# A change to a kernel

A Trainium2 kernel in Tile. Each change is traced through the code before it is run; then its result is given, and at the end why.

## The kernel

This version passes the check below.

~~~python
from contextlib import ExitStack
import numpy as np
import concourse.bass as bass
import concourse.tile as tile
from concourse import mybir
from concourse._compat import with_exitstack
F32 = mybir.dt.float32
U8 = mybir.dt.uint8
AF = mybir.ActivationFunctionType
ALU = mybir.AluOpType
AX = mybir.AxisListType
PSUM = bass.MemoryType.PSUM
P = 128
NT, FT = 8, 16
DI, DS, DC = 32, 16, 4
NQ = 4
NJ = DI * DS // P
DJ = DI // NJ
NG = 4
CG = P // NG
WIN = 8
ROWS = 4
NS = ROWS * P
BAND = 8
GN_EPS = 1e-5
BN_EPS = 1e-5
LN_MIN = 2.0**-6
def _constants(H):
    parts = {}
    neg = np.zeros((NJ, NQ, DJ, NQ, P), np.float32)
    red = np.zeros((P, NQ, NQ, DJ), np.float32)
    gsum = np.zeros((2, NQ, DS, 2, NJ, NQ, DJ), np.float32)
    for q in range(NQ):
        for e in range(DJ):
            neg[:, q, e, q, _state(e)] = -1.0
            red[_state(e), q, q, e] = 1.0
        for g in range(2):
            gsum[g, q, :, g, :, q, :] = 1.0
    parts["neg"] = neg.reshape(P, -1)
    parts["red"] = red.reshape(P, -1)
    parts["gsum"] = gsum.reshape(P, -1)
    parts["group"] = np.kron(np.eye(NG), np.full((CG, CG), 1.0 / CG)).astype(np.float32)
    parts["ident"] = np.eye(P, dtype=np.float32)
    parts["neghalf"] = np.full((P, CG), -0.5, np.float32)
    return _packed(parts)
def _state(e):
    return np.arange(DS) + P - DS if e == DJ - 1 else np.arange(DS) * (DJ - 1) + e
def _bilinear(n):
    m = n // WIN
    at = np.arange(n, dtype=np.float32) * np.float32((m - 1) / (n - 1))
    i0 = np.clip(np.floor(at).astype(np.int32), 0, m - 2)
    return i0, (at - i0.astype(np.float32)).astype(np.float32)
def _segments(n):
    i0, _ = _bilinear(n)
    return [(k, int(np.argmax(i0 == k)), int(np.argmax(i0 == k) + (i0 == k).sum())) for k in range(n // WIN - 1)]
def _upsampling(H):
    iy, fy = _bilinear(H)
    ix, fx = _bilinear(P)
    wx = np.zeros((P // WIN, P), np.float32)
    wx[ix, np.arange(P)] = 1.0 - fx
    wx[ix + 1, np.arange(P)] += fx
    up = np.zeros((2, 4, P // WIN, H // WIN, ROWS, P), np.float32)
    for h in range(H):
        y0, r = divmod(h, WIN)
        for y, f in ((iy[h], 1.0 - fy[h]), (iy[h] + 1, fy[h])):
            if f != 0:
                up[r // ROWS, y - y0 + 1, :, y0, r % ROWS] = f * wx
    return up.reshape(P, -1)
def _packed(parts):
    cols, at = {}, 0
    for name, a in parts.items():
        cols[name] = (at, at + a.shape[1])
        at += a.shape[1]
    return np.ascontiguousarray(np.concatenate(list(parts.values()), axis=1)), cols
def _mamba_layout(w):
    f32 = np.float32
    win, wcv, wx = w["in_proj_w"], w["conv1d_w"], w["x_proj_w"]
    def half(a):
        a = a.reshape(*a.shape[:-2], 2, NQ, NJ, DJ)
        return np.ascontiguousarray(np.swapaxes(a, -3, -2)).reshape(*a.shape[:-4], 2 * P)
    pin = np.zeros((P, NT, DI), f32)
    pcv = np.zeros((P, NT, DI), f32)
    pz = np.zeros((P, NT, DI), f32)
    for t in range(NT):
        pz[t * FT : (t + 1) * FT, t, :] = win[DI:, :].T
        for k in range(DC):
            s = t - (DC - 1) + k
            if s >= 0:
                pin[s * FT : (s + 1) * FT, t, :] = win[:DI, :].T
                pcv[s * FT : (s + 1) * FT, t, :] = wcv[:, 0, k][None, :]
    pdt1 = np.zeros((NJ, NQ, DJ, NJ, NQ, DJ), f32)
    pdt2 = np.zeros((NJ, NQ, DJ, NJ, NQ, DJ), f32)
    pb = np.zeros((NJ, NQ, DJ, NQ, DS), f32)
    pc = np.zeros((NJ, NQ, DJ, NQ, DS), f32)
    alog = np.zeros((NJ, NQ, DJ, NQ, P), f32)
    po = np.zeros((P, NT, DI), f32)
    by_d = wx.reshape(-1, NJ, DJ)
    for q in range(NQ):
        pdt1[:, q, :, :, q, :] = by_d[0][:, :, None, None]
        pdt2[:, q, :, :, q, :] = w["dt_proj_w"][:, 0].reshape(NJ, DJ)[None, None, :, :]
        pb[:, q, :, q, :] = by_d[1 : 1 + DS].transpose(1, 2, 0)
        pc[:, q, :, q, :] = by_d[1 + DS :].transpose(1, 2, 0)
        for e in range(DJ):
            alog[:, q, e, q, _state(e)] = w["A_log"].reshape(NJ, DJ, DS)[:, e, :]
    for t in range(NT):
        po[t * FT : (t + 1) * FT, t, :] = w["out_proj_w"]
    one = np.ones((NT, 1), f32)
    fold, fcols = _packed({"in": half(pin), "cv": half(pcv), "dt1": pdt1.reshape(P, P), "dt2": pdt2.reshape(P, P)})
    keep, kcols = _packed(
        {
            "z": half(pz),
            "xb": pb.reshape(P, -1),
            "xcm": pc.reshape(P, -1),
            "d": half(one * w["D"][None, :])[:P, None],
            "out": half(po).reshape(P, 2, P).transpose(2, 1, 0).reshape(P, -1),
            "conv_b": w["conv_b"][:, None],
            "conv1d_b": half(one * w["conv1d_b"][None, :])[:P, None],
            "dt_b": half(one * w["dt_proj_b"][None, :])[:P, None],
            "gn_w": w["gn_w"][:, None],
            "gn_b": w["gn_b"][:, None],
        }
    )
    return (
        {"conv": _conv_layout(w["conv_w"]), "fold": fold, "alog": alog.reshape(P, -1), "keep": keep},
        {"fold": fcols, "keep": kcols},
    )
def _conv_layout(w):
    return np.ascontiguousarray(w.transpose(1, 2, 3, 0).reshape(P, 9 * P))
def _load_band(nc, pool, src, r0, rows, H):
    xb = pool.tile([P, rows + 2, P + 2], F32, tag="band", name="band")
    lo, hi = max(r0 - 1, 0), min(r0 + rows + 1, H)
    nc.gpsimd.memset(xb[:, :, 0 : P + 2 : P + 1], 0.0)
    if lo == r0:
        nc.gpsimd.memset(xb[:, 0, :], 0.0)
    if hi == r0 + rows:
        nc.gpsimd.memset(xb[:, rows + 1, :], 0.0)
    nc.sync.dma_start(out=xb[:, lo - r0 + 1 : hi - r0 + 1, 1 : P + 1], in_=src[:, lo:hi, :])
    return xb
def _rstd(nc, pool, var, eps, tag):
    v = pool.tile([P, 1], F32, tag=tag + "v", name="rstd_v")
    r = pool.tile([P, 1], F32, tag=tag + "r", name="rstd_r")
    t = pool.tile([P, 1], F32, tag=tag + "t", name="rstd_t")
    nc.vector.tensor_scalar_add(v, var, eps)
    nc.scalar.activation(t, v, AF.Sqrt)
    nc.vector.reciprocal(r, t)
    nc.vector.tensor_tensor(t, r, r, ALU.mult)
    nc.vector.tensor_tensor(t, t, v, ALU.mult)
    nc.vector.tensor_scalar(t, t, -0.5, 1.5, ALU.mult, ALU.add)
    nc.vector.tensor_tensor(r, r, t, ALU.mult)
    return r
def _affine(nc, pool, mean, rstd, gamma, beta, tag):
    s = pool.tile([P, 1], F32, tag=tag + "s", name="aff_s")
    t = pool.tile([P, 1], F32, tag=tag + "b", name="aff_t")
    nc.vector.tensor_tensor(s, rstd, gamma, ALU.mult)
    nc.vector.tensor_tensor(t, mean, s, ALU.mult)
    nc.vector.tensor_tensor(t, beta, t, ALU.subtract)
    return s, t
def _layer_weights(nc, pool, dram, cols, con):
    kc = cols["keep"]
    conv = pool.tile([P, 9, P], F32, tag="conv", name="conv")
    nc.sync.dma_start(out=conv.rearrange("p a b -> p (a b)"), in_=dram["conv"])
    fold = pool.tile([P, cols["fold"]["dt2"][1]], F32, tag="fold", name="fold")
    nc.sync.dma_start(out=fold, in_=dram["fold"])
    keep = pool.tile([P, kc["gn_b"][1]], F32, tag="keep", name="keep")
    nc.sync.dma_start(out=keep, in_=dram["keep"])
    rep = pool.tile([P, NQ, P], F32, tag="rep", name="rep")
    nc.sync.dma_start(out=rep.rearrange("p a b -> p (a b)"), in_=dram["alog"])
    def f(name):
        a, b = cols["fold"][name]
        return fold[:, a:b]
    def k(name):
        a, b = kc[name]
        return keep[:, a:b]
    w_in = pool.tile([P, 2, P], F32, tag="w_in", name="w_in")
    nc.vector.tensor_tensor(w_in.rearrange("p a b -> p (a b)"), f("in"), f("cv"), ALU.mult)
    w_dt = pool.tile([P, P], F32, tag="w_dt", name="w_dt")
    nc.vector.tensor_tensor(w_dt, f("dt1"), f("dt2"), ALU.mult)
    flat = rep.rearrange("p a b -> p (a b)")
    nc.scalar.activation(flat, flat, AF.Exp)
    nc.vector.tensor_tensor(flat, flat, con["neg"], ALU.mult)
    return {
        "conv": conv,
        "in": w_in,
        "z": k("z").rearrange("p (a b) -> p a b", a=2),
        "dt": w_dt,
        "rep": rep,
        "xb": k("xb"),
        "xcm": k("xcm"),
        "d": k("d"),
        "out": k("out").rearrange("p (a b) -> p a b", a=2),
        "conv_b": k("conv_b"),
        "conv1d_b": k("conv1d_b"),
        "dt_b": k("dt_b"),
        "gn_w": k("gn_w"),
        "gn_b": k("gn_b"),
    }
SPAN = NT - 1
BAND_AT = -22.0
CONV_AT = (-12.75, -12.7, -11.6, -11.5, -11.35, -11.25, -11.2, -11.05, -10.85)
TURN_AT = -10.5
IN_AT = (-10.0, -9.75, -9.65, -9.05)
SILU_AT = -8.52
BC_AT = (-8.25, -7.45)
DT_AT = (-7.85, -6.7)
SOFTPLUS_AT = -5.62
PROD_AT = -6.85
OWN_AT = (-6.3, -5.8)
U_AT, OWN_U_AT = -5.0, -4.3
STORE_AT = -4.15
LOAD_AT, INJECT_AT = -3.7, -1.8
REP_AT = -1.2
SUM_AT = 0.35
D_AT = (1.25, 4.2)
V_AT = (3.79, 7.39)
OUT_AT, STATS_AT, KEEP_AT = 7.9, 12.5, 13.85
def _mamba(tc, src, w, con, dst, scratch, stats, H):
    nc = tc.nc
    ctx = ExitStack()
    bandp = ctx.enter_context(tc.tile_pool(name="bandp", bufs=2))
    seq = ctx.enter_context(tc.tile_pool(name="seq", bufs=2))
    tmp = ctx.enter_context(tc.tile_pool(name="tmp", bufs=2))
    st = ctx.enter_context(tc.tile_pool(name="st", bufs=1))
    ps_set = ctx.enter_context(tc.tile_pool(name="ps_set", bufs=3, space=PSUM))
    ps_y = ctx.enter_context(tc.tile_pool(name="ps_y", bufs=1, space=PSUM))
    ps_one = ctx.enter_context(tc.tile_pool(name="ps_one", bufs=1, space=PSUM))
    red = con["red"].rearrange("p (q d) -> p q d", q=NQ)
    gsum = con["gsum"].rearrange("p (g d) -> p g d", g=2)
    ntile = H // ROWS
    live = {}
    bands = {}
    def one():
        return ps_one.tile([P, NS], F32, tag="one", name="one")
    def band(k):
        b, r0 = divmod(k * ROWS, H)
        bands[k * ROWS // BAND] = _load_band(nc, bandp, src[b], r0, BAND, H)
    def conv(k, tap):
        if tap == 0:
            live[k] = {"py": one(), "band": bands[k * ROWS // BAND]}
        xb, py = live[k]["band"], live[k]["py"]
        r = (k * ROWS) % BAND
        kh, kw = divmod(tap, 3)
        nc.tensor.matmul(
            py.rearrange("p (r w) -> p r w", r=ROWS),
            lhsT=w["conv"][:, tap, :],
            rhs=xb[:, r + kh : r + kh + ROWS, kw : kw + P],
            start=(tap == 0),
            stop=(tap == 8),
        )
        if tap == 8:
            yc = live[k]["yc"] = tmp.tile([P, NS], F32, tag="yc", name="yc")
            nc.scalar.activation(yc, py, AF.Identity, bias=w["conv_b"])
    def turn(k):
        s = live[k]
        p = one()
        for r in range(ROWS):
            nc.tensor.transpose(p[:, r * P : (r + 1) * P], s["yc"][:, r * P : (r + 1) * P], con["ident"])
        s["y"] = tmp.tile([P, NS], F32, tag="y", name="y")
        nc.scalar.copy(s["y"], p)
    def project(k, i, g):
        s = live[k]
        if (i, g) == (0, 0):
            s["xc"] = seq.tile([P, 2, NS], F32, tag="xc", name="xc")
            s["zs"] = seq.tile([P, 2, NS], F32, tag="zs", name="zs", bufs=3)
        p = one()
        nc.tensor.matmul(p, lhsT=w[("in", "z")[i]][:, g, :], rhs=s["y"], start=True, stop=True)
        if i == 0:
            nc.scalar.activation(s["xc"][:, g, :], p, AF.Identity, bias=w["conv1d_b"])
        else:
            nc.scalar.copy(s["zs"][:, g, :], p)
    def silu(k):
        for name in ("xc", "zs"):
            nc.scalar.activation(live[k][name], live[k][name], AF.Silu)
    def step(k, g):
        s = live[k]
        if g == 0:
            s["dt"] = seq.tile([P, 2, NS], F32, tag="dt", name="dt")
        p = one()
        nc.tensor.matmul(p, lhsT=w["dt"], rhs=s["xc"][:, g, :], start=True, stop=True)
        nc.scalar.activation(s["dt"][:, g, :], p, AF.Identity, bias=w["dt_b"])
    def softplus(k):
        nc.scalar.activation(live[k]["dt"], live[k]["dt"], AF.Softplus)
    def scaled(k):
        s = live[k]
        u = s["u"] = seq.tile([P, 2, NS], F32, tag="u", name="u")
        nc.gpsimd.tensor_tensor(u, s["dt"], s["xc"], ALU.mult)
    def store(k):
        s = live[k]
        su = s["su"] = scratch.tile([NT, DJ, NJ, NS], F32, tag="su", name="su")
        for g in range(2):
            for j in range(NJ):
                nc.sync.dma_start(
                    out=su[g * NQ : (g + 1) * NQ, :, j, :].rearrange("q e s -> (q e) s"),
                    in_=s["u"][j * NQ * DJ : (j + 1) * NQ * DJ, g, :],
                )
        sb = s["sb"] = scratch.tile([NT - 1, DS, 2, NS], F32, tag="sb", name="sb")
        for i, at in enumerate((0, DS)):
            nc.sync.dma_start(
                out=sb[:, :, i].rearrange("t n s -> (t n) s"), in_=s["bc"][at : at + P - DS, i, :]
            )
    def inout(k, i):
        s = live[k]
        if i == 0:
            s["bc"] = tmp.tile([P, 2, NS], F32, tag="bc", name="bc")
        p = one()
        for g in range(2):
            nc.tensor.matmul(
                p[g * NQ * DS : (g + 1) * NQ * DS, :],
                lhsT=w[("xb", "xcm")[i]],
                rhs=s["xc"][:, g, :],
                start=True,
                stop=True,
            )
        nc.scalar.copy(s["bc"][:, i, :], p)
    def product(k):
        s = live[k]
        s["prod"] = tmp.tile([P, NS], F32, tag="prod", name="prod")
        nc.gpsimd.tensor_tensor(s["prod"], s["bc"][:, 0, :], s["bc"][:, 1, :], ALU.mult)
    def own(k, g):
        s = live[k]
        if g == 0:
            s["t1"] = seq.tile([P, 2, NS], F32, tag="t1", name="t1")
        p = one()
        nc.tensor.matmul(p, lhsT=gsum[:, g, :], rhs=s["prod"], start=True, stop=True)
        nc.scalar.copy(s["t1"][:, g, :], p)
    def own_u(k):
        s = live[k]
        nc.gpsimd.tensor_tensor(s["t1"], s["t1"], s["u"], ALU.mult)
        nc.scalar.activation(s["xc"], s["xc"], AF.Copy, scale=w["d"])
        nc.gpsimd.tensor_tensor(s["t1"], s["t1"], s["xc"], ALU.add)
    def load(k, t):
        s = live[k]
        n = P - DS
        ur = s["ur", t] = st.tile([P, NJ, NS], F32, tag="ur", name="ur", bufs=3)
        u = s["su"][t]
        nc.sync.dma_start(out=ur[:n], in_=u[: DJ - 1].unsqueeze(0).to_broadcast([DS, DJ - 1, NJ, NS]))
        nc.sync.dma_start(out=ur[n:], in_=u[DJ - 1].unsqueeze(0).to_broadcast([DS, NJ, NS]))
        m = s["bc", t] = st.tile([P, 2, NS], F32, tag="bcr", name="bcr", bufs=5)
        b = s["sb"][t]
        nc.sync.dma_start(out=m[:n], in_=b.unsqueeze(1).to_broadcast([DS, DJ - 1, 2, NS]))
        nc.sync.dma_start(out=m[n:], in_=b)
    def inject(k, t):
        s = live[k]
        b = s["h", t] = st.tile([P, NJ, NS], F32, tag="h", name="h", bufs=4)
        nc.gpsimd.tensor_tensor(b, s["ur", t], s["bc", t][:, 0].unsqueeze(1).to_broadcast([P, NJ, NS]), ALU.mult)
    def decay(k, t):
        s = live[k]
        g, q = divmod(t, NQ)
        a = s["a", t] = [ps_set.tile([P, 2, NS], F32, tag="set", name="set") for _ in range(2)]
        for j in range(NJ):
            r = slice(j * NQ * DJ, (j + 1) * NQ * DJ)
            nc.tensor.matmul(
                a[j // 2][:, j % 2, :],
                lhsT=w["rep"][r, q, :],
                rhs=s["dt"][r, g, :],
                start=True,
                stop=True,
                tile_position=(r.start, 0),
            )
        for x in a:
            nc.scalar.activation(x, x, AF.Exp)
    def token(k, t, jp):
        s = live[k]
        if jp == 0:
            s["r", t] = st.tile([P, NJ, NS], F32, tag="r", name="r", bufs=2)
        pt = s["a", t][jp]
        js = slice(2 * jp, 2 * jp + 2)
        nc.vector.tensor_tensor(pt, pt, s["h", t - 1][:, js, :], ALU.mult)
        nc.vector.tensor_tensor(
            s["r", t][:, js, :], pt, s["bc", t - 1][:, 1].unsqueeze(1).to_broadcast([P, 2, NS]), ALU.mult
        )
        if t < NT - 1:
            nc.vector.tensor_tensor(s["h", t][:, js, :], pt, s["h", t][:, js, :], ALU.add)
    def through(k, g):
        s = live[k]
        s["ys", g] = ps_y.tile([P, NS], F32, tag="ys", name="ys")
        nc.tensor.matmul(s["ys", g], lhsT=con["ident"], rhs=s["t1"][:, g, :], start=True, stop=False)
    def gather(k, t):
        s = live[k]
        g, q = divmod(t, NQ)
        r = s.pop(("r", t))
        for j in range(NJ):
            a = j * NQ * DJ
            nc.tensor.matmul(
                s["ys", g][a : a + NQ * DJ, :],
                lhsT=red[:, q, :],
                rhs=r[:, j, :],
                start=False,
                stop=(q == NQ - 1),
                tile_position=(0, a),
            )
    def gate(k, g):
        s = live[k]
        v = s["v", g] = seq.tile([P, NS], F32, tag=f"v{g}", name="v")
        nc.vector.tensor_tensor(v, s["ys", g], s["zs"][:, g, :], ALU.mult)
    def out(k):
        s = live[k]
        po = ps_y.tile([P, NS], F32, tag="ys", name="po")
        for r in range(ROWS):
            for g in range(2):
                nc.tensor.matmul(
                    po[:, r * P : (r + 1) * P],
                    lhsT=s["v", g][:, r * P : (r + 1) * P],
                    rhs=w["out"][:, g, :],
                    start=(g == 0),
                    stop=(g == 1),
                )
        o = s["o"] = tmp.tile([P, NS], F32, tag="o", name="o")
        nc.scalar.copy(o, po)
    def spread(k):
        nc.vector.bn_stats(stats[:, k // ntile, k % ntile, :], live[k]["o"])
    def keep(k):
        b, r0 = divmod(k * ROWS, H)
        nc.sync.dma_start(
            out=dst[b][:, r0 : r0 + ROWS, :].rearrange("p r w -> p (r w)"), in_=live.pop(k)["o"]
        )
    todo = []
    def put(k, at, f, *args):
        todo.append((k * SPAN + at, len(todo), f, (k, *args)))
    for k in range(len(src) * ntile):
        if k * ROWS % BAND == 0:
            put(k, BAND_AT, band)
        for tap in range(9):
            put(k, CONV_AT[tap], conv, tap)
        put(k, TURN_AT, turn)
        for n in range(4):
            put(k, IN_AT[n], project, *divmod(n, 2))
        put(k, SILU_AT, silu)
        for i in range(2):
            put(k, BC_AT[i], inout, i)
        for g in range(2):
            put(k, DT_AT[g], step, g)
        put(k, SOFTPLUS_AT, softplus)
        put(k, PROD_AT, product)
        put(k, U_AT, scaled)
        for g in range(2):
            put(k, OWN_AT[g], own, g)
        put(k, OWN_U_AT, own_u)
        put(k, STORE_AT, store)
        for t in range(NT - 1):
            put(k, LOAD_AT + t, load, t)
            put(k, INJECT_AT + t, inject, t)
        for t in range(1, NT):
            put(k, REP_AT + t, decay, t)
            for jp in range(2):
                put(k, t - 1 + jp / 2, token, t, jp)
            put(k, SUM_AT + t, gather, t)
        for g in range(2):
            put(k, D_AT[g], through, g)
            put(k, V_AT[g], gate, g)
        put(k, OUT_AT, out)
        put(k, STATS_AT, spread)
        put(k, KEEP_AT, keep)
    E = mybir.EngineType
    with tc.manual_schedule(engines={E.PE, E.Activation, E.DVE, E.Pool, E.SP}):
        for _, _, f, args in sorted(todo, key=lambda x: x[:2]):
            f(*args)
    ctx.close()
def _norm(nc, sp, pp, w, con, stats, b):
    mv = sp.tile([P, 2], F32, tag=f"mv{b}", name="mv")
    nc.vector.bn_aggr(mv, stats[:, b].rearrange("p a b -> p (a b)"))
    pm = pp.tile([P, 1], F32, tag="one", name="pm")
    nc.tensor.matmul(pm, lhsT=con["group"], rhs=mv[:, 0:1], start=True, stop=True)
    mean = sp.tile([P, 1], F32, tag=f"mean{b}", name="mean")
    nc.vector.tensor_copy(mean, pm)
    dev = sp.tile([P, 1], F32, tag=f"dev{b}", name="dev")
    nc.vector.tensor_tensor(dev, mv[:, 0:1], mean, ALU.subtract)
    nc.vector.tensor_tensor(dev, dev, dev, ALU.mult)
    nc.vector.tensor_tensor(dev, dev, mv[:, 1:2], ALU.add)
    pv = pp.tile([P, 1], F32, tag="one", name="pv")
    nc.tensor.matmul(pv, lhsT=con["group"], rhs=dev, start=True, stop=True)
    rstd = _rstd(nc, sp, pv, GN_EPS, f"gn{b}")
    return _affine(nc, sp, mean, rstd, w["gn_w"], w["gn_b"], f"gn{b}")
def _gates(tc, src, w, con, y, stats, wm, b1, up, dst, H):
    nc = tc.nc
    B = len(src)
    nh, nw = H // WIN, P // WIN
    npair = nw // 2
    with tc.tile_pool(name="dg", bufs=2) as dp, tc.tile_pool(name="dg1", bufs=1) as sp, tc.tile_pool(
        name="ps_t", bufs=2, space=PSUM
    ) as pst, tc.tile_pool(name="ps_g", bufs=1, space=PSUM) as psg:
        norm = [_norm(nc, sp, psg, w, con, stats, b) for b in range(B)]
        weights = sp.tile([P, nh, ROWS * P], F32, tag="up", name="up")
        nc.sync.dma_start(out=weights.rearrange("p y n -> p (y n)"), in_=up)
        hidden = []
        for b in range(B):
            h = sp.tile([CG, nh + 3, nw], F32, tag=f"hid{b}", name="hid")
            nc.gpsimd.memset(h, 0.0)
            hidden.append(h)
        order = [(b, y0) for b in range(B) for y0 in range(nh)]
        live = {at: {} for at in order}
        def by_row(a, windows=True):
            if windows:
                return a.rearrange("p x r w -> p r x w")
            return a.rearrange("p r (x w) -> p r x w", x=nw)
        def load(b, y0):
            s = live[b, y0]
            rows = slice(y0 * WIN, (y0 + 1) * WIN)
            s["g"] = dp.tile([P, WIN, P], F32, tag="g", name="g", bufs=4)
            nc.sync.dma_start(out=s["g"], in_=y[b][:, rows, :])
            s["xr"] = dp.tile([P, WIN, P], F32, tag="xr", name="xr", bufs=4)
            nc.sync.dma_start(out=s["xr"], in_=src[b][:, rows, :])
        def residual(b, y0):
            s = live[b, y0]
            g, xr = s.pop("g"), s.pop("xr")
            nc.scalar.activation(g, g, AF.Silu, bias=norm[b][1], scale=norm[b][0])
            s["x"] = dp.tile([P, nw, WIN, WIN], F32, tag="x1", name="x1", bufs=14)
            nc.gpsimd.tensor_tensor(by_row(s["x"]), by_row(xr, False), by_row(g, False), ALU.add)
        def turn(b, y0):
            s = live[b, y0]
            x = s["x"].rearrange("p x r w -> p (x r w)")
            pt = pst.tile([P, npair, P], F32, tag="pt", name="pt")
            for k in range(npair):
                nc.tensor.transpose(pt[:, k, :], x[:, k * P : (k + 1) * P], con["ident"])
            s["xt"] = dp.tile([P, npair, P], F32, tag="xt", name="xt")
            nc.vector.tensor_copy(s["xt"], pt)
            s["xq"] = dp.tile([P, npair, P], F32, tag="xq", name="xq")
            nc.scalar.activation(s["xq"], pt, AF.Square)
            sq = dp.tile([P, nw, WIN * WIN], F32, tag="sq", name="sq")
            nc.scalar.activation(sq.rearrange("p x r -> p (x r)"), x, AF.Square)
            s["nsq"] = dp.tile([P, nw], F32, tag="nsq", name="nsq")
            nc.vector.tensor_reduce(s["nsq"], sq, AX.X, ALU.add)
            nc.vector.tensor_scalar_mul(s["nsq"], s["nsq"], -0.5)
        def density(b, y0):
            s = live[b, y0]
            xt, xq, nsq = s.pop("xt"), s.pop("xq"), s.pop("nsq")
            pg = psg.tile([P, 2, 512], F32, tag="pg", name="pg")
            tiles = [(a, a * P // 2, g * CG) for g in range(NG) for a in range(2)]
            for a, pa, c0 in tiles:
                nc.tensor.matmul(
                    pg[c0 : c0 + CG, a, : npair * CG],
                    lhsT=con["neghalf"][pa : pa + P // 2, :],
                    rhs=xq[pa : pa + P // 2, :, c0 : c0 + CG],
                    start=True,
                    stop=False,
                )
            for k in range(npair):
                for a, pa, c0 in tiles:
                    xg = xt[pa : pa + P // 2, k, c0 : c0 + CG]
                    nc.tensor.matmul(
                        pg[c0 : c0 + CG, a, k * CG : (k + 1) * CG],
                        lhsT=xg,
                        rhs=xg,
                        start=False,
                        stop=(k == npair - 1),
                    )
            kk = s["kk"] = dp.tile([P, 2, npair, CG], F32, tag="kk", name="kk", bufs=3)
            nc.vector.tensor_tensor(
                kk,
                pg[:, :, : npair * CG].rearrange("p a (k d) -> p a k d", k=npair),
                nsq.rearrange("p (k a) -> p a k", a=2).unsqueeze(3).to_broadcast([P, 2, npair, CG]),
                ALU.add,
            )
            nc.gpsimd.tensor_scalar_min(kk, kk, 0.0)
            nc.scalar.activation(kk, kk, AF.Exp)
        def total(b, y0):
            s = live[b, y0]
            s["den"] = dp.tile([P, 2, npair], F32, tag="den", name="den")
            nc.vector.tensor_reduce(s["den"], s.pop("kk"), AX.X, ALU.add)
        def hide(b, y0):
            p = psg.tile([CG, nw], F32, tag="one", name="ph")
            nc.tensor.matmul(
                p, lhsT=wm["w1"], rhs=live[b, y0].pop("den").rearrange("p a k -> p k a"), start=True, stop=True
            )
            nc.scalar.activation(hidden[b][:, y0 + 1, :], p, AF.Relu, bias=b1, scale=1.0 / CG)
        def gate(b, y0):
            s = live[b, y0]
            p = psg.tile([P, P], F32, tag="one", name="pz")
            h = hidden[b][:, y0 : y0 + 4, :].rearrange("p y x -> p (y x)")
            for a in range(0, P, P // 2):
                nc.tensor.matmul(p[a : a + P // 2, :], lhsT=h, rhs=wm["w2"], start=True, stop=False)
                nc.tensor.matmul(p[a : a + P // 2, :], lhsT=wm["one"], rhs=wm["b2"], start=False, stop=True)
            s["e"] = dp.tile([P, P], F32, tag="e", name="e")
            nc.scalar.activation(s["e"], p, AF.Exp, scale=-1.0)
        def gain(b, y0):
            e = live[b, y0]["e"]
            nc.vector.tensor_scalar_add(e, e, 1.0)
            nc.vector.reciprocal(e, e)
            nc.vector.tensor_scalar_add(e, e, 0.5)
        def spread(b, y0):
            s = live[b, y0]
            pu = s["pu"] = pst.tile([P, 2 * ROWS, P], F32, tag="pt", name="pu")
            for n in range(2):
                q = slice(n * P // 2, (n + 1) * P // 2)
                nc.tensor.matmul(
                    pu[:, n * ROWS : (n + 1) * ROWS, :].rearrange("p r w -> p (r w)"),
                    lhsT=s["e"][q, :],
                    rhs=weights[q, y0, :],
                    start=True,
                    stop=True,
                )
        def apply(b, y0):
            s = live[b, y0]
            o = s["o"] = dp.tile([P, WIN, P], F32, tag="o", name="o")
            nc.vector.tensor_tensor(by_row(o, False), by_row(s["pu"], False), by_row(s["x"]), ALU.mult)
        def keep(b, y0):
            nc.sync.dma_start(out=dst[b][:, y0 * WIN : (y0 + 1) * WIN, :], in_=live.pop((b, y0))["o"])
        N = len(order)
        stages = ((0, turn), (1, density), (2, total), (3, hide), (5, gate), (6, gain), (6, spread), (7, apply), (7, keep))
        E = mybir.EngineType
        with tc.manual_schedule(engines={E.PE, E.Activation, E.DVE, E.Pool, E.SP}):
            for n in range(-6, N + 8):
                if n % 2 == 0:
                    for m in range(max(n + 4, 0), min(n + 6, N)):
                        load(*order[m])
                    for m in range(max(n + 2, 0), min(n + 4, N)):
                        residual(*order[m])
                for lag, stage in stages:
                    if 0 <= n - lag < N:
                        stage(*order[n - lag])
def _basic_block(tc, src, y, norm, x3, w1, w2, bn, out, B, H):
    nc = tc.nc
    pairs = BAND // 2
    with tc.tile_pool(name="bb", bufs=1) as cp, tc.tile_pool(name="bband", bufs=2) as bp, tc.tile_pool(
        name="ps_c", bufs=2, space=PSUM
    ) as pp:
        def combined():
            return bp.tile([P, 4, pairs, P + 2], F32, tag="comb", name="comb")
        bnc = cp.tile([P, 4], F32, tag="bnc", name="bnc")
        nc.sync.dma_start(out=bnc, in_=bn)
        ws = []
        for n, wd in enumerate((w1, w2)):
            room = [combined().rearrange("p a b c -> p (a b c)")[:, : 9 * P] for _ in range(2)]
            wt, sg = room
            nc.sync.dma_start(out=wt, in_=wd)
            nc.scalar.activation(sg, wt, AF.Sign)
            nc.vector.tensor_tensor(sg, sg, wt, ALU.subtract)
            nc.vector.tensor_tensor(wt, wt, sg, ALU.add)
            u = cp.tile([P, 4, 3, P], F32, tag=f"u{n}", name=f"u{n}")
            g = wt.rearrange("p (k t c) -> p k t c", k=3, t=3)
            half = sg.rearrange("p (k t c) -> p k t c", k=3, t=3)
            nc.vector.tensor_copy(u[:, 0:4:3], g[:, 0:3:2])
            nc.vector.tensor_tensor(half[:, 0], g[:, 0], g[:, 2], ALU.add)
            nc.vector.tensor_tensor(u[:, 1], half[:, 0], g[:, 1], ALU.add)
            nc.vector.tensor_tensor(u[:, 2], half[:, 0], g[:, 1], ALU.subtract)
            nc.vector.tensor_scalar_mul(u[:, 1:3], u[:, 1:3], 0.5)
            ws.append(u)
        Y = cp.tile([P, B, H, P], F32, tag="Y", name="Y")
        def combine(xb):
            v = combined()
            d = [xb[:, k : k + BAND - 1 : 2, :] for k in range(4)]
            nc.gpsimd.tensor_tensor(v[:, 0], d[0], d[2], ALU.subtract)
            nc.vector.tensor_tensor(v[:, 1], d[1], d[2], ALU.add)
            nc.vector.tensor_tensor(v[:, 2], d[2], d[1], ALU.subtract)
            nc.gpsimd.tensor_tensor(v[:, 3], d[1], d[3], ALU.subtract)
            return v
        def conv(u, v, b, r0, stats):
            m = pp.tile([P, 4, pairs, P], F32, tag="m", name="m")
            for i in (1, 2, 0, 3):
                for kw in range(3):
                    nc.tensor.matmul(
                        m[:, i],
                        lhsT=u[:, i, kw, :],
                        rhs=v[:, i, :, kw : kw + P],
                        start=(kw == 0),
                        stop=(kw == 2),
                    )
            m1 = bp.tile([P, pairs, P], F32, tag="m1", name="m1")
            nc.scalar.copy(m1, m[:, 1])
            rows = Y[:, b, r0 : r0 + BAND, :]
            y0, y1 = rows[:, 0:BAND:2, :], rows[:, 1:BAND:2, :]
            nc.vector.tensor_tensor(y0, m1, m[:, 2], ALU.add)
            nc.vector.tensor_tensor(y1, m1, m[:, 2], ALU.subtract)
            nc.vector.tensor_tensor(y0, y0, m[:, 0], ALU.add)
            nc.vector.tensor_tensor(y1, y1, m[:, 3], ALU.subtract)
            for n in range(BAND // ROWS):
                nc.vector.bn_stats(
                    stats[:, (b * H + r0) // ROWS + n, :],
                    rows[:, n * ROWS : (n + 1) * ROWS, :].rearrange("p r w -> p (r w)"),
                )
        def affine(stats, n):
            mv = cp.tile([P, 2], F32, tag=f"mv{n}", name="mv")
            nc.vector.bn_aggr(mv, stats.rearrange("p a b -> p (a b)"))
            rstd = _rstd(nc, cp, mv[:, 1:2], BN_EPS, f"bn{n}")
            return _affine(nc, cp, mv[:, 0:1], rstd, bnc[:, 2 * n : 2 * n + 1], bnc[:, 2 * n + 1 : 2 * n + 2], f"bn{n}")
        def rest():
            return bp.tile([P, BAND + 2, P], F32, tag="xs", name="xs", bufs=3)
        bands = [(b, r0) for b in range(B) for r0 in range(0, H, BAND)]
        def convolve(u, band, n):
            stats = cp.tile([P, B * H // ROWS, 6], F32, tag="st", name="st")
            v = combine(band(*bands[0]))
            for k, at in enumerate(bands):
                ahead = combine(band(*bands[k + 1])) if k + 1 < len(bands) else None
                conv(u, v, *at, stats)
                v = ahead
            return affine(stats, n)
        def first(b, r0):
            xb = _load_band(nc, bp, y[b], r0, BAND, H)
            lo, hi = max(r0 - 1, 0), min(r0 + BAND + 1, H)
            xs = rest()[:, : hi - lo, :]
            nc.sync.dma_start(out=xs, in_=src[b][:, lo:hi, :])
            x = xb[:, lo - r0 + 1 : hi - r0 + 1, 1 : P + 1]
            nc.scalar.activation(x, x, AF.Silu, bias=norm[b][1], scale=norm[b][0])
            nc.gpsimd.tensor_tensor(x, x, xs, ALU.add)
            nc.scalar.dma_start(out=x3[b][:, r0 : r0 + BAND, :], in_=xb[:, 1 : BAND + 1, 1 : P + 1])
            return xb
        s1, t1 = convolve(ws[0], first, 0)
        last = {}
        def second(b, r0):
            hb = bp.tile([P, BAND + 2, P + 2], F32, tag="band", name="hband")
            nc.gpsimd.memset(hb[:, :, 0 : P + 2 : P + 1], 0.0)
            if r0 == 0:
                nc.gpsimd.memset(hb[:, 0, :], 0.0)
                top = 1
            else:
                nc.gpsimd.tensor_copy(hb[:, 0:2, 1 : P + 1], last[b][:, BAND : BAND + 2, 1 : P + 1])
                top = 2
            end = BAND + 2
            if r0 + BAND == H:
                end -= 1
                nc.gpsimd.memset(hb[:, end, :], 0.0)
            nc.scalar.activation(
                hb[:, top:end, 1 : P + 1], Y[:, b, r0 + top - 1 : r0 + end - 1, :], AF.Relu, bias=t1, scale=s1
            )
            last[b] = hb
            return hb
        s2, t2 = convolve(ws[1], second, 1)
        for b, r0 in bands:
            xr = rest()[:, :BAND, :]
            nc.sync.dma_start(out=xr, in_=x3[b][:, r0 : r0 + BAND, :])
            nc.vector.scalar_tensor_tensor(xr, Y[:, b, r0 : r0 + BAND, :], s2, xr, ALU.mult, ALU.add)
            nc.scalar.activation(xr, xr, AF.Relu, bias=t2)
            nc.scalar.dma_start(out=out[b, :, r0 : r0 + BAND, :], in_=xr)
@with_exitstack
def _program(ctx, tc, d, cols, out):
    nc = tc.nc
    B, _, H, _ = d["x"].shape
    dram = ctx.enter_context(tc.tile_pool(name="dram", bufs=1, space=bass.MemoryType.DRAM))
    x2 = [dram.tile([P, H, P], F32, tag=f"x2_{b}", name=f"x2_{b}") for b in range(B)]
    x3 = [dram.tile([P, H, P], F32, tag=f"x3_{b}", name=f"x3_{b}") for b in range(B)]
    scratch = ctx.enter_context(tc.tile_pool(name="scratch", bufs=3, space=bass.MemoryType.DRAM))
    npool = ctx.enter_context(tc.tile_pool(name="norm", bufs=1))
    with tc.tile_pool(name="const", bufs=1) as cp, tc.tile_pool(name="wts", bufs=1) as wp:
        cc = cols["const"]
        ct = cp.tile([P, cc["neghalf"][1]], F32, tag="ct", name="ct")
        nc.sync.dma_start(out=ct, in_=d["const"])
        con = {k: ct[:, a:b] for k, (a, b) in cc.items()}
        w1 = cp.tile([P, CG], F32, tag="w1", name="w1")
        nc.sync.dma_start(out=w1, in_=d["w1t"])
        w2 = cp.tile([CG, 2 * P + P // 2], F32, tag="w2", name="w2")
        nc.sync.dma_start(out=w2, in_=d["w2b"])
        b1 = cp.tile([CG, 1], F32, tag="b1", name="b1")
        nc.sync.dma_start(out=b1, in_=d["b1"])
        wm = {"w1": w1, "w2": w2[:, :P], "b2": w2[:, P : 2 * P], "one": w2[:, 2 * P :]}
        y = [dram.tile([P, H, P], F32, tag=f"y_{b}", name=f"y_{b}") for b in range(B)]
        def layer(src, n):
            w = _layer_weights(nc, wp, {k: d[f"L{n}_{k}"] for k in ("conv", "fold", "alog", "keep")}, cols[n], con)
            stats = wp.tile([P, B, H // ROWS, 6], F32, tag="stats", name="stats")
            _mamba(tc, src, w, con, y, scratch, stats, H)
            return w, stats
        x = [d["x"][b] for b in range(B)]
        w, stats = layer(x, 0)
        _gates(tc, x, w, con, y, stats, wm, b1, d["up"], x2, H)
        w, stats = layer(x2, 2)
        with tc.tile_pool(name="ps_n", bufs=1, space=PSUM) as pp:
            norm = [_norm(nc, npool, pp, w, con, stats, b) for b in range(B)]
    _basic_block(tc, x2, y, norm, x3, d["L3_w1"], d["L3_w2"], d["L3_bn"], out, B, H)
def _host_layout(inputs):
    x = np.ascontiguousarray(inputs["x"])
    dev, cols = {"x": x}, {}
    dev["const"], cols["const"] = _constants(x.shape[2])
    for n in (0, 2):
        pre = f"L{n}_conv_"
        arrays, cols[n] = _mamba_layout({k[len(pre) :]: np.asarray(v) for k, v in inputs.items() if k.startswith(pre)})
        dev.update({f"L{n}_{k}": v for k, v in arrays.items()})
    dev["w1t"] = np.ascontiguousarray(np.asarray(inputs["L1_conv_w1"]).T)
    w2b = np.zeros((CG, 2 * P + P // 2), np.float32)
    w2b[:, :P] = np.asarray(inputs["L1_conv_w2"]).T
    w2b[0, P : 2 * P] = np.asarray(inputs["L1_conv_b2"])
    w2b[:, 2 * P :] = 1.0
    dev["w2b"] = w2b
    dev["b1"] = np.ascontiguousarray(np.asarray(inputs["L1_conv_b1"])[:, None])
    dev["up"] = _upsampling(x.shape[2])
    for k in ("w1", "w2"):
        dev[f"L3_{k}"] = _conv_layout(np.asarray(inputs[f"L3_conv_{k}"]))
    dev["L3_bn"] = np.ascontiguousarray(
        np.stack([np.asarray(inputs[f"L3_conv_{k}"]) for k in ("gamma1", "beta1", "gamma2", "beta2")], axis=1)
    )
    return dev, cols
def kernel(**inputs):
    import concourse.bacc as _bacc
    from concourse.bass_utils import run_bass_kernel_spmd as _run
    dev, cols = _host_layout(inputs)
    nc = _bacc.Bacc("TRN2", target_bir_lowering=False, num_devices=1)
    arrays, aps = {}, {}
    for name, a in dev.items():
        arrays[f"in_{name}_dram"] = a
        aps[name] = nc.dram_tensor(f"in_{name}_dram", a.shape, mybir.dt.from_np(a.dtype), kind="ExternalInput").ap()
    out = nc.dram_tensor("out_0_dram", dev["x"].shape, F32, kind="ExternalOutput").ap()
    with tile.TileContext(nc) as tc:
        _program(tc, aps, cols, out)
    r = _run(nc, [arrays], core_ids=[0])
    return r.results[0]["out_0_dram"]
~~~

## The check

Each version is built for the chip and then run in the instruction-level simulator with its race detector on. The run must end, and the outputs must be finite and agree with the reference within bounds. A version can fail by a data race, a semaphore race, a deadlock, NaN or inf, wrong values, a read of memory that it has not written, or a refusal by the build. The simulator fills memory that was never written with NaN and refuses most reads of bytes that still belong to an earlier tile. Tile gives a tile its slot at its first write; tiles of one tag take their slots in the order in which the code first writes them, while other ready work may be reordered; a deadlock over slots is found when the kernel is built. The race detector takes semaphore waits and drains, with what follows from them, as order. Queue order serves between TensorE's matmuls and transposes, except in the row-tile case below; on another engine it does not order a compute instruction's write after an earlier compute instruction's read, whatever the distance. It also counts as data races, when nothing orders them, two engines on one PSUM bank and 32-partition quadrant, reads included; two matmuls from different row tiles of one tiling mode into one bank and quadrant; and two Pool instructions in which different Q7 cores both read or both write the same 16 partitions, the cores being counted from each operand's start partition. A wait on an engine's compute instruction covers its earlier compute instructions. Most reads of SBUF or PSUM bytes last written under another tensor's name are refused, padding included.

## Change 1, to the kernel above

~~~diff
--- before.py
+++ after.py
@@ -478,7 +478,7 @@
     with tc.tile_pool(name="dg", bufs=2) as dp, tc.tile_pool(name="dg1", bufs=1) as sp, tc.tile_pool(
         name="ps_t", bufs=2, space=PSUM
     ) as pst, tc.tile_pool(name="ps_g", bufs=1, space=PSUM) as psg:
-        norm = [_norm(nc, sp, psg, w, con, stats, b) for b in range(B)]
+        norm = {}
         weights = sp.tile([P, nh, ROWS * P], F32, tag="up", name="up")
         nc.sync.dma_start(out=weights.rearrange("p y n -> p (y n)"), in_=up)
         hidden = []
@@ -503,7 +503,7 @@
             s = live[b, y0]
             g, xr = s.pop("g"), s.pop("xr")
             nc.scalar.activation(g, g, AF.Silu, bias=norm[b][1], scale=norm[b][0])
-            s["x"] = dp.tile([P, nw, WIN, WIN], F32, tag="x1", name="x1", bufs=14)
+            s["x"] = dp.tile([P, nw, WIN, WIN], F32, tag="x1", name="x1", bufs=15)
             nc.gpsimd.tensor_tensor(by_row(s["x"]), by_row(xr, False), by_row(g, False), ALU.add)
         def turn(b, y0):
             s = live[b, y0]
@@ -515,15 +515,17 @@
             nc.vector.tensor_copy(s["xt"], pt)
             s["xq"] = dp.tile([P, npair, P], F32, tag="xq", name="xq")
             nc.scalar.activation(s["xq"], pt, AF.Square)
-            sq = dp.tile([P, nw, WIN * WIN], F32, tag="sq", name="sq")
-            nc.scalar.activation(sq.rearrange("p x r -> p (x r)"), x, AF.Square)
-            s["nsq"] = dp.tile([P, nw], F32, tag="nsq", name="nsq")
-            nc.vector.tensor_reduce(s["nsq"], sq, AX.X, ALU.add)
+            s["sq"] = dp.tile([P, nw, WIN * WIN], F32, tag="sq", name="sq")
+            nc.scalar.activation(s["sq"].rearrange("p x r -> p (x r)"), x, AF.Square)
+        def norms(b, y0):
+            s = live[b, y0]
+            s["nsq"] = dp.tile([P, nw], F32, tag="nsq", name="nsq", bufs=3)
+            nc.vector.tensor_reduce(s["nsq"], s.pop("sq"), AX.X, ALU.add)
             nc.vector.tensor_scalar_mul(s["nsq"], s["nsq"], -0.5)
-        def density(b, y0):
-            s = live[b, y0]
-            xt, xq, nsq = s.pop("xt"), s.pop("xq"), s.pop("nsq")
-            pg = psg.tile([P, 2, 512], F32, tag="pg", name="pg")
+        def gram(b, y0):
+            s = live[b, y0]
+            xt, xq = s.pop("xt"), s.pop("xq")
+            pg = s["pg"] = psg.tile([P, 2, 512], F32, tag="pg", name="pg")
             tiles = [(a, a * P // 2, g * CG) for g in range(NG) for a in range(2)]
             for a, pa, c0 in tiles:
                 nc.tensor.matmul(
@@ -543,6 +545,9 @@
                         start=False,
                         stop=(k == npair - 1),
                     )
+        def distance(b, y0):
+            s = live[b, y0]
+            pg, nsq = s.pop("pg"), s.pop("nsq")
             kk = s["kk"] = dp.tile([P, 2, npair, CG], F32, tag="kk", name="kk", bufs=3)
             nc.vector.tensor_tensor(
                 kk,
@@ -551,26 +556,32 @@
                 ALU.add,
             )
             nc.gpsimd.tensor_scalar_min(kk, kk, 0.0)
+        def density(b, y0):
+            kk = live[b, y0]["kk"]
             nc.scalar.activation(kk, kk, AF.Exp)
         def total(b, y0):
             s = live[b, y0]
             s["den"] = dp.tile([P, 2, npair], F32, tag="den", name="den")
             nc.vector.tensor_reduce(s["den"], s.pop("kk"), AX.X, ALU.add)
         def hide(b, y0):
-            p = psg.tile([CG, nw], F32, tag="one", name="ph")
+            s = live[b, y0]
+            s["ph"] = psg.tile([CG, nw], F32, tag="one", name="ph")
             nc.tensor.matmul(
-                p, lhsT=wm["w1"], rhs=live[b, y0].pop("den").rearrange("p a k -> p k a"), start=True, stop=True
+                s["ph"], lhsT=wm["w1"], rhs=s.pop("den").rearrange("p a k -> p k a"), start=True, stop=True
             )
-            nc.scalar.activation(hidden[b][:, y0 + 1, :], p, AF.Relu, bias=b1, scale=1.0 / CG)
+        def hide_relu(b, y0):
+            nc.scalar.activation(hidden[b][:, y0 + 1, :], live[b, y0].pop("ph"), AF.Relu, bias=b1, scale=1.0 / CG)
         def gate(b, y0):
             s = live[b, y0]
-            p = psg.tile([P, P], F32, tag="one", name="pz")
+            p = s["pz"] = psg.tile([P, P], F32, tag="two", name="pz")
             h = hidden[b][:, y0 : y0 + 4, :].rearrange("p y x -> p (y x)")
             for a in range(0, P, P // 2):
                 nc.tensor.matmul(p[a : a + P // 2, :], lhsT=h, rhs=wm["w2"], start=True, stop=False)
                 nc.tensor.matmul(p[a : a + P // 2, :], lhsT=wm["one"], rhs=wm["b2"], start=False, stop=True)
+        def gate_exp(b, y0):
+            s = live[b, y0]
             s["e"] = dp.tile([P, P], F32, tag="e", name="e")
-            nc.scalar.activation(s["e"], p, AF.Exp, scale=-1.0)
+            nc.scalar.activation(s["e"], s.pop("pz"), AF.Exp, scale=-1.0)
         def gain(b, y0):
             e = live[b, y0]["e"]
             nc.vector.tensor_scalar_add(e, e, 1.0)
@@ -595,14 +606,32 @@
         def keep(b, y0):
             nc.sync.dma_start(out=dst[b][:, y0 * WIN : (y0 + 1) * WIN, :], in_=live.pop((b, y0))["o"])
         N = len(order)
-        stages = ((0, turn), (1, density), (2, total), (3, hide), (5, gate), (6, gain), (6, spread), (7, apply), (7, keep))
+        stages = (
+            (3, density),
+            (6, hide_relu),
+            (8, gate_exp),
+            (1, norms),
+            (2, distance),
+            (0, turn),
+            (4, total),
+            (9, gain),
+            (10, apply),
+            (10, keep),
+            (1, gram),
+            (7, gate),
+            (5, hide),
+            (9, spread),
+        )
         E = mybir.EngineType
         with tc.manual_schedule(engines={E.PE, E.Activation, E.DVE, E.Pool, E.SP}):
-            for n in range(-6, N + 8):
+            for n in range(-6, N + 11):
                 if n % 2 == 0:
                     for m in range(max(n + 4, 0), min(n + 6, N)):
                         load(*order[m])
                     for m in range(max(n + 2, 0), min(n + 4, N)):
+                        b = order[m][0]
+                        if b not in norm:
+                            norm[b] = _norm(nc, sp, psg, w, con, stats, b)
                         residual(*order[m])
                 for lag, stage in stages:
                     if 0 <= n - lag < N:
~~~

### Trace

1. The hunks in order.
 - `norm` becomes a dict. The `_norm` calls, with PSUM tag `one` of `psg`, move out of the line before the schedule.
 - `x1` goes from 14 to 15 slots.
 - `turn` loses the row-norm reduction, which becomes `norms` (tag `nsq`, 3 slots).
 - `density` splits into `gram` (PE, tag `pg`), `distance` (DVE and Pool, tag `kk`) and `density` (Exp on ACT).
 - `hide` splits into `hide` (PE, `ph`, tag `one`) and `hide_relu` (ACT).
 - `gate` splits into `gate` (PE, `pz`, new tag `two`) and `gate_exp` (ACT).
 - The stage table is reordered, with lags up to 10. The tick range ends at N+10. `_norm` is called inside the tick loop, just before the first `residual` of each batch.

2. PSUM space. `pt` is 8*128*4 = 4096 bytes, two slots, so 4 banks. `pg` is 2*512*4 = 4096 bytes, 2 banks. `one` and `two` take a bank each. The total is 8 banks of 8. It fits exactly.

3. SBUF growth is one `x1` slot, 4096 bytes, plus a small `nsq` slot. H and B are not printed, so a total cannot be formed.

4. Is 15 enough for `x1`? At the start of an even tick n, `residual` writes through m = n+3. The last `apply` done is item n-11, so items n-10 to n+3 are live: 14 tiles. Enough.

5. Do the double buffers survive the new order?
 - `xt`/`xq`: `turn(m+1)` comes before `gram(m)` in tick m+1 and uses the second slot. `turn(m+2)` follows `gram(m)`.
 - `sq`: `norms(m)` at tick m+1 comes before `turn(m+1)`.
 - `pg`: `distance(m)` at tick m+2 comes before `gram(m+1)`.
 - `kk`: `distance(m+2)` at tick m+4 comes before `total(m)`, so three tiles are live, with 3 slots. `distance(m+3)` comes after it.
 - `den`: `total(m+2)` at tick m+6 follows `hide(m)` at m+5.
 - `two`: `gate_exp(m)` comes before `gate(m+1)` in tick m+8.
 - `e`: written at m+8, last read by `spread` at m+9, with the next reuse at m+10.
None of these waits on something later in its own queue.

6. The shared `pt` tag is written in the order pt(n), pu(n-9), pt(n+1), pu(n-8). pt(n+1) can take pt(n)'s slot, read out in tick n. pu(n-8) follows `apply(n-10+1)`, the reader of pu(n-9), in tick n+1. This closes.

7. Does `gate` read `hidden` rows too early? `hidden[b][:, y0 : y0 + 4, :]` holds rows y0-1 to y0+2. `hide_relu` of row y0+1 is at tick y0+7, ahead of `gate(y0)` in that tick; row y0+2 is written only at tick y0+8. So the fourth slice is still the memset's 0.0. Its weight is `up[..., y - y0 + 1, ...]` with y at most iy+1. For row 8*y0+7, at = (8*y0+7)*(nh-1)/(8*nh-1), which is below y0+1. So iy ≤ y0 and index 3 has weight zero. The early value is finite and multiplied by zero, so the results are unchanged.

8. Last ticks: `apply` and `keep` of item N-1 run at n = N+9, inside `range(-6, N + 11)`. `live.pop` takes the tile `o` in `keep` after `apply`. Nothing is dropped.

9. Now the moved `_norm`. Batch 0: m = 0 falls in `range(max(n + 2, 0), ...)` at n = -2. No `ph` has been written, so `pm` and `pv` use `one` in turn: `pm` is read by `tensor_copy` before `pv` is needed. `norm[0]` exists before its Silu reads it. This call is clean.

10. Batch 1, if there is one: its first item is m = nh. With nh even it appears at tick n = nh-2. For H = 128, nh = 16 and n = 14. What holds `one` then? In tick 13, `hide` with lag 5 writes `ph` of item 8. Its reader, `hide_relu` with lag 6, is emitted in tick 14, among the stages. The `_norm` call stands before the stages of tick 14. With H = 64, nh = 8 and n = 6: `ph` of item 0 comes from tick 5 and is read in tick 6, the same picture.

11. So `pm` asks for the only `one` slot (`psg` has `bufs=1`) while `ph` of item 8 is unread. Slots go in written order, so `nc.tensor.matmul(pm, ...)` waits for `hide_relu(8)`, an ACT instruction. What precedes that on ACT? `_norm` contains `_rstd`, whose `nc.scalar.activation(t, v, AF.Sqrt)` is on ACT. Its `v` comes from `pv`, whose matmul reads `dev`, which needs `mean`, copied from `pm`. The two `residual` Silu instructions, needing `norm[1]`, also stand ahead of `hide_relu(8)`.

12. Could ACT run `hide_relu(8)` first? The loop is under `tc.manual_schedule(engines={E.PE, E.Activation, E.DVE, E.Pool, E.SP})`, and the written tick order is evidently the issue order of those engines. The Trainium skill's PSUM page says the ScalarE queue is strict FIFO, so nothing overtakes on the chip either. The cycle is: pm matmul → `hide_relu(8)` → Sqrt → pv matmul → `mean` → pm matmul. In the old code both `_norm` calls stood ahead of the schedule, before any `ph`, so no such cycle existed.

13. Is there a second batch? The value of B is in an unprinted shape. The code allocates per-batch `x2_{b}`, `norm[b]` and `hid{b}`, and `_basic_block` holds Y at B*H*512 bytes. The lazy `if b not in norm` has a purpose beyond a delayed start only for several batches. B = 1 would escape the cycle; so would a map with nh below 8.

14. Weighing: buffers, banks, halo and tail all close. The only fault is the `one` slot shared by `ph` and the second batch's `pm`, a cycle certain on every run in written order once B ≥ 2 and nh ≥ 8. The forecast is a deadlock over slots, found when the kernel is built, before any value is computed.

Verdict before the run: it deadlocks (chance of passing: 12 in 100).

### Result

The version deadlocked.

~~~text
DeadlockException: Deadlock detected!
Tile keep_22551 (needed by I-22552, InstDMACopy from kernel.py::165) is waiting for a slot of tag 'keep' (without tag= or offset=, a tile's tag is its name) of pool 'wts' (bufs=1); all of that tag's slots are held by keep_86.
Tile pm_20089 (needed by I-20090, InstMatmult from kernel.py::462) is waiting for a slot of tag 'one' of pool 'ps_g' (bufs=1); all of that tag's slots are held by ph_20074.
If the tiles on a line above must be live at the same time, raise bufs= for their tag or give some of them another tag.
  line 818, in kernel: with tile.TileContext(nc) as tc:
~~~

## Trying a fix

Steps 10 to 12 found this fault: the message's `pm_20089` asks for tag `one` of `ps_g` while `ph_20074` holds its only slot. The `keep_22551` line likely follows, since batch 1's `_affine` still has to read `keep_86`. `pt` has a slot already drained at that point.

~~~diff
--- before.py
+++ after.py
@@ -456,8 +456,8 @@
             f(*args)
     ctx.close()
-def _norm(nc, sp, pp, w, con, stats, b):
+def _norm(nc, sp, pp, w, con, stats, b, tag="one"):
     mv = sp.tile([P, 2], F32, tag=f"mv{b}", name="mv")
     nc.vector.bn_aggr(mv, stats[:, b].rearrange("p a b -> p (a b)"))
-    pm = pp.tile([P, 1], F32, tag="one", name="pm")
+    pm = pp.tile([P, 1], F32, tag=tag, name="pm")
     nc.tensor.matmul(pm, lhsT=con["group"], rhs=mv[:, 0:1], start=True, stop=True)
     mean = sp.tile([P, 1], F32, tag=f"mean{b}", name="mean")
@@ -467,5 +467,5 @@
     nc.vector.tensor_tensor(dev, dev, dev, ALU.mult)
     nc.vector.tensor_tensor(dev, dev, mv[:, 1:2], ALU.add)
-    pv = pp.tile([P, 1], F32, tag="one", name="pv")
+    pv = pp.tile([P, 1], F32, tag=tag, name="pv")
     nc.tensor.matmul(pv, lhsT=con["group"], rhs=dev, start=True, stop=True)
     rstd = _rstd(nc, sp, pv, GN_EPS, f"gn{b}")
@@ -632,5 +632,5 @@
                         b = order[m][0]
                         if b not in norm:
-                            norm[b] = _norm(nc, sp, psg, w, con, stats, b)
+                            norm[b] = _norm(nc, sp, pst, w, con, stats, b, "pt")
                         residual(*order[m])
                 for lag, stage in stages:
~~~

Between ticks one `pt` slot holds an unread `pu`, but the other holds the last `turn` tile, whose readers are already issued. `pm` takes it, `pv` follows after the `mean` copy, and the next `turn` follows `pv`; the pending `pu` waits for its `apply` undisturbed. PSUM stays at 8 banks and the late norm call stays. The remaining risk is a second fault hidden by the deadlock, such as SBUF space or the halo argument of step 7. Chance of passing: 85 in 100.

The patched version passed the check.

The run confirms that the build now orders and the version passes the check; it was not run on a chip. The patch cures the fault: `pm` and `pv` take the drained `pt` slot, so neither waits for a `ph`. The sentence that one slot holds an unread `pu` between ticks holds only once `spread` has run, from tick 9 on. At batch 0's call, at n = -2, no `pt` tile exists yet and `pm` takes a free slot. The late call stays. Given up is some freedom of the `pt` ring, since the next `turn` must follow the read of `pv`. Calling every `_norm` before the schedule would also mend it, but gives up the late call.

## Why change 1 failed

A slot is freed only after its tile's readers, and under `manual_schedule` the written order binds on each listed engine, here all five. When all slots of a tag are held, the first write of the next tile, and whatever depends on it, must therefore not stand in an engine's queue ahead of the instruction that frees the slot. In the earlier passing kernel every `_norm` ran before the schedule, when no `ph` existed, so each `pm` and `pv` waited at most for readers written before it.

On a chip. The build stops while the instructions are being ordered, so no program exists and nothing reaches a chip.

The trace in hindsight. The forecast was right. Steps 10 to 12 decided it, and the patched version bears them out: with `pm` and `pv` off tag `one`, it passes.

Step 13 is false in "so would a map with nh below 8". That is sure only for at most two batches: with nh = 4 and three batches, item 8 comes at n = 6, after `hide(0)` in tick 5, and the same cycle arises.

Step 13 also rested on an unprinted shape, the batch count, and inferred several batches from the code. The result settles this: a `pm` blocked by a `ph` cannot belong to batch 0, so there are at least two. The counts of steps 2, 4 to 8 and 10 recompute as stated. Step 3 left the space total open; the patched version keeps the 15 slots of `x1` and passes, so the space suffices. No second fault showed.

To carry over. When a helper that allocates a tile is moved into a manually scheduled pipeline, check at its new place, for every call, which tiles hold the slots of its tag. The readers that free the slot it needs must not be queued, on any engine, behind an instruction that depends on the helper's tile. Readers written before the helper meet this.
